# A change to a kernel

A Trainium2 kernel in raw Bass. Each change is traced through the code before it is run; then its result is given, and at the end why.

## The inputs

From the reference program:

~~~python
kernel_name = 'mk_conv_preact_d2_conv_nchw256_49dd4a'
_drawn_inputs = setup_inputs
def setup_inputs(seed: int = 0):
    np.random.seed(seed)
    _w = jnp.asarray
    def _rec_inputs():
        import jax
        import jax.numpy as jnp
        _gk = jax.random.key(seed)
        x = -0.0002023 + 1 * jax.random.normal(jax.random.fold_in(_gk, 1), (8, 256, 56, 56), jnp.float32)
        return x
    x = _rec_inputs()
    def _L0_conv_setup():
        import jax, jax.numpy as jnp
        import numpy as np
        KH, KW = (3, 3)
        PAD = 1
        STRIDE = 1
        IN_CH, OUT_CH = (256, 256)
        SPARSITY = 0.9
        key = jax.random.key(seed)
        kx, kw, km = jax.random.split(key, 3)
        x = jax.random.normal(kx, (8, IN_CH, 56, 56), dtype=jnp.float32)
        in_feats = IN_CH * KH * KW
        w_dense = jax.random.normal(kw, (OUT_CH, in_feats), dtype=jnp.float32) * 0.05
        mask = (jax.random.uniform(km, (OUT_CH, in_feats)) > SPARSITY).astype(jnp.float32)
        weight = w_dense * mask
        return {'x': x, 'weight': weight}
    _L0_conv_all = _L0_conv_setup()
    _L0_conv_in = {k: v for k, v in _L0_conv_all.items() if k in ('weight', )}
    del _L0_conv_all
    def _L1_conv_setup():
        import jax, jax.numpy as jnp
        from jax import lax
        import numpy as np
        WS = 4
        DIM = 8
        HEADS = 32
        TOT = 256
        CIN = 256
        COUT = 256
        NS = 1
        BN_EPS = 1e-05
        def _avg_pool5(x):
            s = lax.reduce_window(x, 0.0, lax.add, (1, 1, 5, 5), (1, 1, 1, 1), [(0, 0), (0, 0), (2, 2), (2, 2)])
            return s / 25.0
        key = jax.random.key(seed)
        k0, k1, k2 = jax.random.split(key, 3)
        B, H, W = (4, 192, 192)
        x = jax.random.normal(k0, (B, CIN, H, W), jnp.float32)
        qkv_w = jax.random.normal(k1, (3 * TOT, CIN), jnp.float32) * 0.02
        proj_w = jax.random.normal(k2, (COUT, TOT * (1 + NS)), jnp.float32) * 0.02
        bn_gamma = jnp.ones((COUT,), jnp.float32)
        bn_beta = jnp.zeros((COUT,), jnp.float32)
        bn_mean = jnp.zeros((COUT,), jnp.float32)
        bn_var = jnp.ones((COUT,), jnp.float32)
        return {'x': x, 'qkv_w': qkv_w, 'proj_w': proj_w, 'bn_gamma': bn_gamma, 'bn_beta': bn_beta, 'bn_mean': bn_mean, 'bn_var': bn_var}
    _L1_conv_all = _L1_conv_setup()
    _L1_conv_in = {k: v for k, v in _L1_conv_all.items() if k in ('qkv_w', 'proj_w', 'bn_gamma', 'bn_beta', 'bn_mean', 'bn_var', )}
    del _L1_conv_all
    return {
        "x": x,
        "L0_conv_weight": _L0_conv_in["weight"],
        "L1_conv_qkv_w": _L1_conv_in["qkv_w"],
        "L1_conv_proj_w": _L1_conv_in["proj_w"],
        "L1_conv_bn_gamma": _L1_conv_in["bn_gamma"],
        "L1_conv_bn_beta": _L1_conv_in["bn_beta"],
        "L1_conv_bn_mean": _L1_conv_in["bn_mean"],
        "L1_conv_bn_var": _L1_conv_in["bn_var"],
    }
def setup_inputs(seed=0):
    import zlib
    import numpy as np
    out = dict(_drawn_inputs(seed))
    spreads = {'L1_conv_bn_gamma': (1.0, 0.6),
     'L1_conv_bn_beta': (0.0, 0.1),
     'L1_conv_bn_mean': (0.0, 0.1),
     'L1_conv_bn_var': (1.0, 0.6)}
    factors = {}
    for name, (base, spread) in spreads.items():
        noise = np.random.default_rng([zlib.crc32(name.encode()), seed]).standard_normal(out[name].shape)
        drawn = base * np.exp(spread * noise) if base else spread * noise
        out[name] = jnp.asarray(drawn.astype(out[name].dtype))
    for name, factor in factors.items():
        out[name] = (out[name] * factor).astype(out[name].dtype)
    return out
~~~

## The kernel

This version passes the check below. Parts that the changes do not touch are left out, as marked.

~~~python
import numpy as np
import concourse.bass as bass
from concourse import mybir
from contextlib import ExitStack
F32 = mybir.dt.float32
F32R = mybir.dt.float32r
ALU = mybir.AluOpType
ACT = mybir.ActivationFunctionType
AXIS = mybir.AxisListType
B, C, H, W = 8, 256, 56, 56
P = 128
KT = C // P
MT = C // P
HW = H * W
TAPS = 3
PADW = W + 2
PRODUCTS = (1, 2, 0, 3)
PARTS = ((0, 0), (0, 1), (1, 0))
PAIRS = W // 2
CONV_H = 14
CONV_CHUNKS = H // CONV_H
CONV_IN = CONV_H + 2
CONV_N = CONV_H * PAIRS
CONV_D = KT * CONV_IN * PAIRS
CONV_STEPS = CONV_CHUNKS * len(PRODUCTS)
ALL_STEPS = B * CONV_STEPS
XP_STEPS = 2 * CONV_CHUNKS - 1
TAPS_K = KT * TAPS * C
WS = 4
TOK = WS * WS
WIN_PER_ROW = W // WS
ROWS = H // WS
ROW_TOK = WIN_PER_ROW * TOK
NWIN = 8
TT = NWIN * TOK
WINDOWS = ROWS * WIN_PER_ROW
TILES = -(-WINDOWS // NWIN)
CHUNKS = 7
CHUNK = HW // CHUNKS
DIM = 8
G = 2 * C // P
QUADS = P // 32
HEADS_Q = 32 // DIM
PLACES = 4
QW = HEADS_Q * (DIM + 1)
HEADS_B = G * HEADS_Q
SLOTS = NWIN + 1
GN_GROUP = C // 32
GN_EPS = 1e-5
BN_EPS = 1e-5
DEN_EPS = 1e-15
POOL_SCALE = 1.0 / 25.0
HEAD_ROWS = ROWS - 2
HEAD = HEAD_ROWS * ROW_TOK
DMA = 16
SET_UP = 5
WARM_GROUP_NORM, WARM_FIRST_TILE, WARM_TILE, WARM_START = 4, 16, 12, 22
CONSTS = 10
BANK_Q = 0
BANK_KV = 1
BANK_O = 2
BANK_A = 4
BANK_G = 2
BANK_IDLE = 3
BANK_C = ((4, 5), (6, 7))
Y0 = 2 * PLACES * QW
def conv_bank(v, mt):
    c, kk = v // len(PRODUCTS) % CONV_CHUNKS, v % len(PRODUCTS)
    if (c, kk) == (0, len(PRODUCTS) - 1):
        return BANK_O + mt
    if (c, kk) == (1, 0):
        return (BANK_Q, BANK_KV)[mt]
    return BANK_C[kk % 2][mt]
def tile_units(t):
    return 2 if (t + 1) * NWIN <= WINDOWS else 1
def parts_of_tile(t):
    first, end = t * NWIN, min((t + 1) * NWIN, WINDOWS)
    while first < end:
        row, col = divmod(first, WIN_PER_ROW)
        n = min(end - first, WIN_PER_ROW - col)
        yield row, col, n, first - t * NWIN
        first += n
STATS_AT = {(1 + (i + 1) // 4, (i + 1) % 4): i for i in range(CHUNKS)}
LOOPED = TILES - 5
FIRST_LOOPED = 1
def gn0_of(img):
    return 2 * img - 1 if img else 0
def gn1_of(img):
    return 2 * img + 2 if img < B - 1 else 2 * img + 1
def build(nc, x, w_conv, w_q, w_kv, w_proj, bn, gavg, pool_m, ident, hmask, vinit, out):
    ctx = ExitStack()
    with ctx:
        def sb(name, shape, dtype=F32):
            return ctx.enter_context(nc.sbuf_tensor(name, shape, dtype))
        def sem(name):
            return ctx.enter_context(nc.semaphore(name))
# ... lines 97 to 140 left out
        ps = ctx.enter_context(nc.psum_tensor("ps", [P, 8, 512], F32))
# ... lines 142 to 168 left out
        vp_raw = sem("vp_raw")
        q_ready = sem("q_ready")
# ... lines 171 to 179 left out
        conv_added = sem("conv_added")
# ... lines 181 to 206 left out
        def xs_row(img, mt, row):
            return xs[:, img % 2, mt, row * ROW_TOK:(row + 1) * ROW_TOK]
        def held(eng, value):
            return value if isinstance(value, int) else eng.to_reg(value)
        @block.sync
        def _(sp):
            def load_x(img, part):
                lo, hi, loaded = ((0, HEAD, x_loaded), (HEAD, HW, x_tail_loaded))[part]
                for kt in range(KT):
                    sp.dma_start(xs[:, img % 2, kt, lo:hi], x[img, kt * P:(kt + 1) * P, lo:hi]).then_inc(loaded, DMA)
            def store_row(b, row):
                t = ((row + 1) * WIN_PER_ROW - 1) // NWIN
                sp.wait_ge(out_ready, b * TILES + t + 1)
                for mt in range(MT):
                    sp.dma_start(out[b, mt * P:(mt + 1) * P, row * ROW_TOK:(row + 1) * ROW_TOK],
                                 xs_row(b, mt, row)).then_inc(stored, DMA)
# ... lines 223 to 234 left out
            sp.wait_ge(x_tail_loaded, KT * DMA)
            sp.wait_ge(w_ready, len(PRODUCTS))
            load_x(1, 0)
            load_x(1, 1)
# ... lines 239 to 246 left out
        def _(pe):
            def keep_warm(n, bank=BANK_IDLE):
                for _ in range(n):
                    nc.tensor.matmul(ps[:, bank, :], wkv[:, 0, 0, 0:P], wkv[:, 0, 0, :], start=True, stop=True)
            def product(v, mt):
                kk = v % len(PRODUCTS)
                k = PRODUCTS[kk]
                if v < len(PRODUCTS):
                    pe.wait_ge(w_ready, kk + 1)
                pe.wait_ge(d_low, v + 1)
                pe.wait_ge(conv_added, 2 * v + mt + 1)
                n = 0
                for part_w, part_d in PARTS:
                    for kt in range(KT):
                        for dy in range(TAPS):
                            d0 = (kt * CONV_IN + dy) * PAIRS
                            last = nc.tensor.matmul(
                                ps[:, conv_bank(v, mt), 0:CONV_N],
                                wc[:, part_w, k, kt * TAPS + dy, mt * P:(mt + 1) * P],
                                dp[:, kk % 2, part_d, d0:d0 + CONV_N],
                                start=(n == 0), stop=(n == len(PARTS) * KT * TAPS - 1))
                            n += 1
                last.then_inc(conv_done, 1)
            def group_sum(n, s):
                pe.wait_ge(gn_in, 2 * n + s + 1)
                src = mv[:, :, 0] if s == 0 else dev[:, 1, :]
                nc.tensor.matmul(ps[:, BANK_G, s * KT:(s + 1) * KT], gav[:], src,
                                 start=True, stop=True).then_inc(gsum_done, 1)
            def keys_values(n, e):
                pe.wait_ge(xh_low, n)
                for i, (part_w, part_x) in enumerate(PARTS):
                    for kt in range(KT):
                        last = nc.tensor.matmul(ps[0:TT, BANK_KV, :], xt[:, part_x, e, kt, :], wkv[:, part_w, kt, :],
                                                start=(i == 0 and kt == 0), stop=(i == len(PARTS) - 1 and kt == KT - 1))
                last.then_inc(kv_done, 1)
            def q_of_tile(e):
                for mt in range(MT):
                    for kt in range(KT):
                        last = nc.tensor.matmul(ps[:, BANK_Q, mt * TT:(mt + 1) * TT],
                                                wq[:, kt, mt * P:(mt + 1) * P], xh[:, e, kt, :],
                                                start=(kt == 0), stop=(kt == KT - 1))
                last.then_inc(q_done, 1)
            def pooled(n):
                pe.wait_ge(kv_low, n)
                for part in range(2):
                    last = nc.tensor.matmul(ps[0:TT, BANK_KV, :], poolm[:], kv_part[:, part, :],
                                            start=(part == 0), stop=(part == 1))
                last.then_inc(pool_done, 1)
            def keys_times_values(h, e, units):
                for gg in range(2):
                    for r in range(units):
                        for q in range(QUADS):
                            k0 = h * C + gg * P + 32 * q
                            v0 = (gg * QUADS + q) * QW
                            last = nc.tensor.matmul(
                                ps[32 * q:32 * q + 32, BANK_A + 2 * h + r, gg * PLACES * QW:(gg + 1) * PLACES * QW],
                                kr[64 * r:64 * r + 64, e, k0:k0 + 32],
                                ve[64 * r:64 * r + 64, e, :, h, v0:v0 + QW], start=True, stop=True)
                last.then_inc(ktv_done, 1)
            def attend(e, units):
                for u in range(units):
                    for g in range(G):
                        for r in range(2):
                            for c in range(4):
                                w = 4 * u + c
                                k0 = ((g % 2) * PLACES + c) * QW
                                last = nc.tensor.matmul(
                                    ps[32 * c:32 * c + 32, BANK_O + r, (u * G + g) * QW:(u * G + g + 1) * QW],
                                    qs[64 * r:64 * r + 64, g, e, w * 32:w * 32 + 32],
                                    kvm[64 * r:64 * r + 64, g // 2, u, k0:k0 + QW],
                                    start=True, stop=True)
                last.then_inc(att_done, 1)
            def project(e, units):
                n = units * TT // 2
                for mt in range(MT):
                    for q in range(QUADS):
                        last = nc.tensor.matmul(ps[:, BANK_A + mt, Y0:Y0 + n],
                                                wp[:, q, mt * P:(mt + 1) * P], at[:, q, e, 0:n],
                                                start=(q == 0), stop=(q == QUADS - 1))
                last.then_inc(proj_done, 1)
            def turn(units):
                for r in range(2):
                    for u in range(units):
                        last = nc.tensor.transpose(ps[:, BANK_O + r, u * P:(u + 1) * P],
                                                   ao[:, (2 * r + u) * P:(2 * r + u + 1) * P], idn[:])
                    last.then_inc(tr_done, 1)
            def tile(T, e, s=None, v=None):
                def is_tile(d):
                    return s is None or 0 <= s + d < TILES
                def units(d):
                    return 2 if s is None else tile_units(s + d)
                n0, n1, n2, n3, n4 = [held(pe, T + d) for d in range(5)]
                masks, own_mask = held(pe, T * 2 + 2), held(pe, T * 2 + 3)
                pe.wait_ge(w_loaded, DMA)
                pe.wait_ge(masked, masks)
                pe.wait_ge(q_ready, n1)
                pe.wait_ge(qp_ready, n1)
                if is_tile(-1):
                    pe.wait_ge(at_ready, n0)
                attend(e, units(0))
                if is_tile(1):
                    pe.wait_ge(w_loaded, DMA)
                    pe.wait_ge(v_ready, n2)
                    if is_tile(-2):
                        pe.wait_ge(y_ready, n0)
                    keys_times_values(0, 1 - e, units(1))
                    pe.wait_ge(w_loaded, DMA)
                    pe.wait_ge(vp_ready, n2)
                    keys_times_values(1, 1 - e, units(1))
                if is_tile(2):
                    pe.wait_ge(q_ready, n2)
                    q_of_tile(e)
                if v is not None and not is_tile(2):
                    if is_tile(1):
                        pe.wait_ge(q_ready, n2)
                        product(v, 0)
                    else:
                        pe.wait_ge(vp_raw, n1)
                        product(v, 1)
                pe.wait_ge(ao_ready, n1)
                turn(units(0))
                if is_tile(2):
                    pooled(n3)
                if is_tile(-1):
                    if is_tile(1):
                        pe.wait_ge(masked, own_mask)
                    else:
                        pe.wait_ge(y_ready, n0)
                    project(1 - e, 2)
                if is_tile(3):
                    pe.wait_ge(xh_low, n4)
                    pe.wait_ge(vp_raw, n3)
                    keys_values(n4, 1 - e)
            def first_keys_times_values(b):
                pe.wait_ge(w_loaded, DMA)
                pe.wait_ge(v_ready, b * TILES + 1)
                keys_times_values(0, 0, 2)
                pe.wait_ge(w_loaded, DMA)
                pe.wait_ge(vp_ready, b * TILES + 1)
                keys_times_values(1, 0, 2)
            def attention(b):
                t0 = b * TILES
                v = (b + 1) * CONV_STEPS + len(PRODUCTS) if b + 1 < B else None
                pe.wait_ge(q_ready, t0 + 1)
                q_of_tile(1)
                if b + 1 == B:
                    first_keys_times_values(b)
                pe.wait_ge(xh_low, t0 + 3)
                pe.wait_ge(vp_raw, t0 + 2)
                keys_values(t0 + 3, 0)
                if b + 1 < B:
                    pe.wait_ge(conv_added, 2 * v + 4)
                for s in range(FIRST_LOOPED):
                    tile(t0 + s, s % 2, s)
                with pe.Fori(0, LOOPED // 2) as i:
                    for e in range(2):
                        tile(t0 + i * 2 + (FIRST_LOOPED + e), (FIRST_LOOPED + e) % 2)
                for s in range(FIRST_LOOPED + LOOPED, TILES):
                    tile(t0 + s, s % 2, s, v)
            def last_tile(b):
                pe.wait_ge(at_ready, (b + 1) * TILES)
                pe.wait_ge(y_ready, (b + 1) * TILES)
                project(0, 1)
            def first_tile(b):
                pe.wait_ge(xh_low, b * TILES + 1)
                keys_values(b * TILES + 1, 0)
                pe.wait_ge(y_ready, b * TILES + 1)
                q_of_tile(0)
            def second_tile(b):
                pe.wait_ge(xh_low, b * TILES + 2)
                pe.wait_ge(vp_raw, b * TILES + 1)
                keys_values(b * TILES + 2, 1)
            def later_chunks(b):
                for c in range(1, CONV_CHUNKS):
                    for kk in range(len(PRODUCTS)):
                        v = b * CONV_STEPS + c * len(PRODUCTS) + kk
                        if b >= 1 and (c, kk) == (1, 0):
                            continue
                        if b >= 1 and (c, kk) == (1, 2):
                            pe.wait_ge(y_ready, b * TILES + 1)
                        product(v, 0)
                        if b >= 1 and (c, kk) == (1, 1):
                            last_tile(b - 1)
                        if b + 1 < B and (c, kk) == (CONV_CHUNKS - 1, 1):
                            group_sum(gn0_of(b + 1), 1)
                        product(v, 1)
                        if b + 1 < B and (c, kk) == (CONV_CHUNKS - 1, 0):
                            group_sum(gn0_of(b + 1), 0)
            def first_chunk(b):
                v = (b + 1) * CONV_STEPS
                product(v, 0)
                group_sum(gn1_of(b), 0)
                product(v, 1)
                group_sum(gn1_of(b), 1)
                product(v + 1, 0)
                product(v + 1, 1)
                first_tile(b)
                product(v + 2, 0)
                pooled(b * TILES + 1)
                product(v + 2, 1)
                second_tile(b)
                product(v + 3, 0)
                pooled(b * TILES + 2)
                pe.wait_ge(conv_added, 2 * (v + 3) + 4)
                first_keys_times_values(b)
                product(v + 3, 1)
            pe.wait_ge(gav_loaded, DMA)
            for s in range(2):
                group_sum(0, s)
            for _ in range(WARM_START):
                nc.tensor.matmul(ps[:, BANK_IDLE, 0:P], gav[:], gav[:], start=True, stop=True)
            for v in range(len(PRODUCTS)):
                for mt in range(MT):
                    product(v, mt)
            pe.wait_ge(att_w_low, 1)
            pe.wait_ge(c_loaded, CONSTS * DMA)
            for b in range(B):
                later_chunks(b)
                if b + 1 < B:
                    first_chunk(b)
                else:
                    group_sum(gn1_of(b), 0)
                    keep_warm(WARM_GROUP_NORM)
# ... lines 470 to 477 left out
                attention(b)
            last_tile(B - 1)
        @block.scalar
        def _(act):
            def root(n):
                act.wait_ge(gn_var, n + 1)
                nc.scalar.activation(dev[:, 3, :], dev[:, 2, :], ACT.Sqrt).then_inc(root_ready, 1)
            def split(v):
                act.wait_ge(d_ready, v + 1)
                if v >= 2:
                    act.wait_ge(conv_done, 2 * v - 2)
                nc.scalar.copy(dp[:, v % 2, 0, :], dt[:, v % 2, :]).then_inc(d_high, 1)
            def split_tile(b, t):
                act.wait_ge(xh_ready, b * TILES + t + 1)
                if t >= 2:
                    act.wait_ge(kv_done, b * TILES + t - 1)
                nc.scalar.copy(xt[:, 0, t % 2], xh[:, t % 2]).then_inc(xh_high, 1)
            def keys_values(b, t):
                act.wait_ge(kv_done, b * TILES + t + 1)
                if t >= 1:
                    act.wait_ge(pool_done, b * TILES + t)
                nc.scalar.copy(kv_part[:, 0, :], ps[0:TT, BANK_KV, :])
                if t >= 2:
                    act.wait_ge(ktv_done, 2 * (b * TILES + t) - 3)
                nc.scalar.activation(kr[:, t % 2, 0:C], ps[0:TT, BANK_KV, 0:C], ACT.Relu)
                for e in range(PLACES):
                    last = nc.scalar.activation(
                        ve[:, t % 2, e, 0].rearrange("p (n m) -> p n m", m=DIM + 1)[:, :, 0:DIM],
                        ps[0:TT, BANK_KV, C:2 * C].rearrange("p (n m) -> p n m", m=DIM),
                        ACT.Copy, scale=vmask[:, e:e + 1])
                last.then_inc(v_ready, 1)
            def pooled_keys_values(b, t):
                act.wait_ge(pool_done, b * TILES + t + 1)
                nc.scalar.activation(kr[:, t % 2, C:2 * C], ps[0:TT, BANK_KV, 0:C], ACT.Relu, scale=POOL_SCALE)
                if b or t:
                    act.wait_ge(vp_ready, b * TILES + t)
                nc.scalar.activation(vpraw[:], ps[0:TT, BANK_KV, C:2 * C], ACT.Copy, scale=POOL_SCALE).then_inc(vp_raw, 1)
            def q_of_tile(b, t):
                act.wait_ge(q_done, b * TILES + t + 1)
                if t >= 1:
                    act.wait_ge(qsum_ready, b * TILES + t)
                nc.scalar.copy(qraw[:], ps[:, BANK_Q, 0:MT * TT]).then_inc(qraw_ready, 1)
                if t >= 2:
                    act.wait_ge(att_done, b * TILES + t - 1)
                for a in range(2):
                    last = nc.scalar.activation(
                        qs[:, 0:MT, t % 2, :].rearrange("p m (w a t) -> p m w a t", a=2, t=TOK)[:, :, :, a, :],
                        ps[:, BANK_Q, 0:MT * TT].rearrange("p (m w t) -> p m w t", m=MT, t=TOK),
                        ACT.Relu, scale=qmask[:, a:a + 1])
                last.then_inc(q_ready, 1)
            def batch_norm(b, t):
                n = tile_units(t) * TT // 2
                act.wait_ge(proj_done, b * TILES + t + 1)
                if t >= 2 or b and t == 0:
                    act.wait_ge(out_ready, b * TILES + t - min(t, 1))
                for mt in range(MT):
                    last = nc.scalar.activation(yb[:, t % 2, mt, 0:n], ps[:, BANK_A + mt, Y0:Y0 + n],
                                                ACT.Identity, bias=bns[:, mt:mt + 1], scale=bni[:, mt:mt + 1])
                last.then_inc(y_ready, 1)
            def turned(b, t):
                n = tile_units(t)
                for r in range(2):
                    act.wait_ge(tr_done, 2 * (b * TILES + t) + r + 1)
                    last = nc.scalar.copy(
                        at[:, 2 * r:2 * r + 2, t % 2, 0:n * 64].rearrange("p a (w t) -> p w a t", t=TOK),
                        ps[:, BANK_O + r, 0:n * P].rearrange("p (w a t) -> p w a t", a=2, t=TOK))
                last.then_inc(at_ready, 1)
            def attention(b):
                for s in range(-1, TILES):
                    if s >= 0:
                        turned(b, s)
                    if 0 <= s < TILES - 2:
                        pooled_keys_values(b, s + 2)
                    if s + 2 < TILES:
                        q_of_tile(b, s + 2)
                    if s >= 1:
                        batch_norm(b, s - 1)
                    if s + 4 < TILES:
                        split_tile(b, s + 4)
                    if s + 3 < TILES:
                        keys_values(b, s + 3)
            def later_chunks(b):
                for c in range(1, CONV_CHUNKS):
                    for kk in range(len(PRODUCTS)):
                        v = b * CONV_STEPS + c * len(PRODUCTS) + kk
                        if b + 1 < B and (c, kk) == (CONV_CHUNKS - 1, 1):
                            root(gn0_of(b + 1))
                        if v + 2 < ALL_STEPS:
                            split(v + 2)
                        if b >= 1 and (c, kk) == (1, 0):
                            batch_norm(b - 1, TILES - 1)
            def first_chunk(b):
                v = (b + 1) * CONV_STEPS
                root(gn1_of(b))
                split(v + 2)
                split_tile(b, 0)
                split_tile(b, 1)
                split(v + 3)
                keys_values(b, 0)
                q_of_tile(b, 0)
                pooled_keys_values(b, 0)
                split(v + 4)
                split_tile(b, 2)
                keys_values(b, 1)
                pooled_keys_values(b, 1)
                split(v + 5)
            act.wait_ge(bn_step, 1)
            nc.scalar.activation(bnt[:, 1, :], bnt[:, 0, :], ACT.Sqrt).then_inc(bn_ready, 1)
            act.wait_ge(w_loaded, DMA)
            for n, k in enumerate((0, 3, 1, 2)):
                if n >= 2:
                    act.wait_ge(w_step, n + 2)
                nc.scalar.copy(wc[:, 0, k], wprod[k]).then_inc(w_high, 1)
            root(0)
            for v in range(2):
                split(v)
            act.wait_ge(c_loaded, CONSTS * DMA)
            nc.scalar.copy(wkv[:, 0], wkv_raw).then_inc(att_w_high, 1)
            nc.scalar.copy(poolm[:], poolm_raw).then_inc(y_ready, 1)
            act.wait_ge(bn_step, 9)
            for v in range(len(PRODUCTS)):
                split(v + 2)
            for b in range(B):
                later_chunks(b)
                if b + 1 < B:
                    first_chunk(b)
                else:
                    root(gn1_of(b))
                    split_tile(b, 0)
                    split_tile(b, 1)
                    keys_values(b, 0)
                    q_of_tile(b, 0)
                    pooled_keys_values(b, 0)
                    split_tile(b, 2)
# ... lines 612 to 616 left out
        def _(dve):
            def step(n, k, ins):
                ins.then_inc(gn_step, 1)
                dve.wait_ge(gn_step, 8 * n + k)
            def channel_stats(n, stats):
                for kt in range(KT):
                    last = nc.vector.bn_aggr(mv[:, kt, :], stats[:, kt, :, :].rearrange("p c s -> p (c s)"))
                last.then_inc(gn_in, 1)
            def group_means(n, dst):
                dve.wait_ge(gn_in, 2 * n + 1)
                dve.wait_ge(gsum_done, 2 * n + 1)
                step(n, 1, nc.vector.tensor_copy(dst[:, 0, :], ps[:, BANK_G, 0:KT]))
                step(n, 2, nc.vector.tensor_tensor(dev[:, 0, :], mv[:, :, 0], dst[:, 0, :], ALU.subtract))
                step(n, 3, nc.vector.tensor_tensor(dev[:, 7, :], dev[:, 0, :], dev[:, 0, :], ALU.mult))
                nc.vector.tensor_tensor(dev[:, 1, :], dev[:, 7, :], mv[:, :, 1], ALU.add).then_inc(gn_in, 1)
            def group_variances(n):
                dve.wait_ge(gsum_done, 2 * n + 2)
                nc.vector.tensor_scalar(dev[:, 2, :], ps[:, BANK_G, KT:2 * KT], GN_EPS, None,
                                        ALU.add).then_inc(gn_var, 1)
            def group_norm_end(n, dst):
                dve.wait_ge(gn_var, n + 1)
                dve.wait_ge(root_ready, n + 1)
                step(n, 4, nc.vector.reciprocal(dev[:, 4, :], dev[:, 3, :]))
                step(n, 5, nc.vector.tensor_tensor(dev[:, 5, :], dev[:, 4, :], dev[:, 2, :], ALU.mult))
                step(n, 6, nc.vector.tensor_tensor(dev[:, 6, :], dev[:, 5, :], dev[:, 3, :], ALU.add))
                step(n, 7, nc.vector.tensor_scalar(dev[:, 7, :], dev[:, 6, :], 0.5, None, ALU.mult))
                step(n, 8, nc.vector.reciprocal(dst[:, 1, :], dev[:, 7, :]))
            def stats_x(img, i):
                for kt in range(KT):
                    last = nc.vector.bn_stats(st0[:, kt, i, :], xs[:, img % 2, kt, i * CHUNK:(i + 1) * CHUNK])
                last.then_inc(st0_done, 1)
            def fill_xp(img, row, rows, to):
                for kt in range(KT):
                    last = nc.vector.tensor_scalar(
                        xp[:, kt, to:to + rows, 1:W + 1],
                        xs[:, img % 2, kt, row * W:(row + rows) * W].rearrange("p (y x) -> p y x", x=W),
                        gn0[:, 0, kt:kt + 1], gn0[:, 1, kt:kt + 1], ALU.subtract, ALU.mult)
                return last
            def xp_of_chunk(img, c):
                if img or c:
                    dve.wait_ge(d_ready, img * CONV_STEPS + c * len(PRODUCTS))
                if c == 0:
                    for col in (0, PADW - 1):
                        nc.vector.memset(xp[:, :, 1:CONV_IN, col], 0.0)
                    nc.vector.memset(xp[:, :, 0, :], 0.0)
                    fill_xp(img, 0, CONV_IN - 1, 1).then_inc(xp_ready, 1)
                else:
                    edge = int(c == CONV_CHUNKS - 1)
                    nc.vector.tensor_copy(xp[:, :, 0:2, :], xp[:, :, CONV_H:CONV_IN, :]).then_inc(xp_ready, 1)
# ... lines 666 to 669 left out
            def product_inputs(v):
                if v >= ALL_STEPS:
                    return
                (img, c), kk = divmod(v // len(PRODUCTS), CONV_CHUNKS), v % len(PRODUCTS)
                if kk == 0:
                    xp_of_chunk(img, c)
                    dve.wait_ge(xp_ready, img * XP_STEPS + c * 2 + 1)
# ... lines 677 to 679 left out
                in0, in1, op = ((d[0], d[2], ALU.subtract), (d[1], d[2], ALU.add),
                                (d[2], d[1], ALU.subtract), (d[1], d[3], ALU.subtract))[PRODUCTS[kk]]
                nc.vector.tensor_tensor(dt[:, v % 2, :].rearrange("p (y x) -> p y x", x=PAIRS),
                                        in0, in1, op).then_inc(d_ready, 1)
            def low_parts(v):
                if v >= ALL_STEPS:
                    return
                dve.wait_ge(d_high, v + 1)
                nc.vector.tensor_tensor(dp[:, v % 2, 1, :], dt[:, v % 2, :], dp[:, v % 2, 0, :].bitcast(F32),
                                        ALU.subtract).then_inc(d_low, 1)
            def add_product(v, mt):
                (img, c), kk = divmod(v // len(PRODUCTS), CONV_CHUNKS), v % len(PRODUCTS)
                k = PRODUCTS[kk]
                dve.wait_ge(conv_done, 2 * v + mt + 1)
                if kk:
                    dve.wait_ge(conv_added, 2 * v + mt + 3)
                pair = xs[:, img % 2, mt, c * (CONV_H * W):(c + 1) * (CONV_H * W)].rearrange("p (n e) -> p n e", e=2)
                for e, op in {0: ((0, ALU.add),), 1: ((0, ALU.add), (1, ALU.add)),
                              2: ((0, ALU.add), (1, ALU.subtract)), 3: ((1, ALU.subtract),)}[k]:
                    last = nc.vector.tensor_tensor(pair[:, :, e], pair[:, :, e],
                                                   ps[:, conv_bank(v, mt), 0:CONV_N], op)
                last.then_inc(conv_added, 1)
                if kk == len(PRODUCTS) - 1:
                    dve.wait_ge(conv_added, 2 * v + mt + 5)
                    for half in range(2):
                        o = c * (CONV_H * W) + half * CONV_N
                        last = nc.vector.bn_stats(st1[:, mt, 2 * c + half, :], xs[:, img % 2, mt, o:o + CONV_N])
                    last.then_inc(st1_done, 1)
            def later_chunks(b):
                for c in range(1, CONV_CHUNKS):
                    for kk in range(len(PRODUCTS)):
                        v = b * CONV_STEPS + c * len(PRODUCTS) + kk
                        at = (c, kk) if b + 1 < B else None
                        low_parts(v + 1)
                        if at == (CONV_CHUNKS - 1, 1):
                            group_means(gn0_of(b + 1), gn0)
                        if at == (CONV_CHUNKS - 1, 2):
                            group_norm_end(gn0_of(b + 1), gn0)
                        product_inputs(v + 2)
                        if at == (CONV_CHUNKS - 1, 0):
                            dve.wait_ge(st0_done, (b + 2) * CHUNKS)
                            channel_stats(gn0_of(b + 1), st0)
                        add_product(v, 0)
                        if at == (CONV_CHUNKS - 1, 1):
                            group_variances(gn0_of(b + 1))
                        add_product(v, 1)
                        if at in STATS_AT:
                            if STATS_AT[at] == 0:
                                dve.wait_ge(x_loaded, (b + 2) * (KT * DMA))
# ... lines 729 to 731 left out
            def first_chunk(b):
                v = (b + 1) * CONV_STEPS
                n = gn1_of(b)
                dve.wait_ge(st1_done, (b + 1) * (CONV_CHUNKS * MT))
                channel_stats(n, st1)
                low_parts(v + 1)
                group_means(n, gn1)
                product_inputs(v + 2)
                add_product(v, 0)
                group_variances(n)
                add_product(v, 1)
                group_norm_end(n, gn1)
                normalize_tile(b, 0)
                low_parts(v + 2)
                tile_low(b, 0)
                normalize_tile(b, 1)
                product_inputs(v + 3)
                tile_low(b, 1)
                add_product(v + 1, 0)
                add_product(v + 1, 1)
                low_parts(v + 3)
                kv_low_part(b, 0)
                product_inputs(v + 4)
                add_product(v + 2, 0)
                normalize_tile(b, 2)
                add_product(v + 2, 1)
                tile_low(b, 2)
                low_parts(v + 4)
                kv_low_part(b, 1)
                product_inputs(v + 5)
                add_product(v + 3, 0)
                mask(b, 0, 0)
                mask(b, 0, 1)
                pooled_q(b, 0)
                add_product(v + 3, 1)
            def normalize_tile(b, t):
                if t >= 2:
                    dve.wait_ge(q_done, b * TILES + t - 1)
                    dve.wait_ge(xh_high, b * TILES + t - 1)
                for row, col, n, first in parts_of_tile(t):
                    for kt in range(KT):
                        last = nc.vector.tensor_scalar(
                            xh[:, t % 2, kt, first * TOK:(first + n) * TOK].rearrange("p (w r c) -> p w r c", r=WS, c=WS),
                            xs_row(b, kt, row).rearrange("p (r w c) -> p w r c", r=WS, c=WS)[:, col:col + n],
                            gn1[:, 0, kt:kt + 1], gn1[:, 1, kt:kt + 1], ALU.subtract, ALU.mult)
                last.then_inc(xh_ready, 1)
            def tile_low(b, t):
                dve.wait_ge(xh_high, b * TILES + t + 1)
                nc.vector.tensor_tensor(xt[:, 1, t % 2], xh[:, t % 2], xt[:, 0, t % 2].bitcast(F32),
                                        ALU.subtract).then_inc(xh_low, 1)
            def kv_low_part(b, t):
                dve.wait_ge(v_ready, b * TILES + t + 1)
                nc.vector.tensor_tensor(kv_part[:, 1, :], ps[0:TT, BANK_KV, :], kv_part[:, 0, :].bitcast(F32),
                                        ALU.subtract).then_inc(kv_low, 1)
            def weights(b, t):
                n = tile_units(t) * HEADS_B
                o = ps[0:TT, BANK_O:BANK_O + 2, 0:n * (DIM + 1)].rearrange("p r (h m) -> p r h m", m=DIM + 1)
                dve.wait_ge(att_done, b * TILES + t + 1)
                nc.vector.tensor_scalar(den[:, :, 0:n], o[:, :, :, DIM], DEN_EPS, None, ALU.add).then_inc(den_ready, 1)
                dve.wait_ge(den_ready, b * TILES + t + 1)
                nc.vector.reciprocal(rcp[:, :, 0:n], den[:, :, 0:n]).then_inc(rcp_ready, 1)
            def outputs(b, t):
                n = tile_units(t) * HEADS_B
                o = ps[0:TT, BANK_O:BANK_O + 2, 0:n * (DIM + 1)].rearrange("p r (h m) -> p r h m", m=DIM + 1)
                dve.wait_ge(rcp_ready, b * TILES + t + 1)
                if t >= 1:
                    dve.wait_ge(tr_done, 2 * (b * TILES + t))
                nc.vector.tensor_tensor(
                    ao[:].rearrange("p (r h m) -> p r h m", r=2, m=DIM)[:, :, 0:n, :], o[:, :, :, 0:DIM],
                    rcp[:, :, 0:n].unsqueeze(3).to_broadcast([TT, 2, n, DIM]),
                    ALU.mult).then_inc(ao_ready, 1)
            def mask(b, t, h):
                n = tile_units(t)
                dve.wait_ge(ktv_done, 2 * (b * TILES + t) + h + 1)
                nc.vector.tensor_tensor(
                    kvm[:, h, 0:n].rearrange("p r (g c) -> p r g c", g=2),
                    ps[:, BANK_A + 2 * h:BANK_A + 2 * h + n, 0:2 * PLACES * QW].rearrange("p r (g c) -> p r g c", g=2),
                    hm4[:].unsqueeze(1).unsqueeze(1).to_broadcast([P, n, 2, PLACES * QW]),
                    ALU.mult).then_inc(masked, 1)
            def pooled_q(b, t):
                dve.wait_ge(qsum_ready, b * TILES + t + 1)
                if t >= 2:
                    dve.wait_ge(att_done, b * TILES + t - 1)
                for a in range(2):
                    last = nc.vector.tensor_scalar(
                        qs[:, MT:G, t % 2, :].rearrange("p m (w a t) -> p m w a t", a=2, t=TOK)[:, :, :, a, :],
                        qsum[:].rearrange("p (m w t) -> p m w t", m=MT, t=TOK),
                        qmaskp[:, a:a + 1], 0.0, ALU.mult, ALU.max)
                last.then_inc(qp_ready, 1)
            def attention(b):
                normalize_tile(b, 3)
                tile_low(b, 3)
                for s in range(TILES):
                    weights(b, s)
                    outputs(b, s)
                    if s + 2 < TILES:
                        kv_low_part(b, s + 2)
                    if s + 1 < TILES:
                        mask(b, s + 1, 0)
                        mask(b, s + 1, 1)
                        pooled_q(b, s + 1)
                    if s + 4 < TILES:
                        normalize_tile(b, s + 4)
                        tile_low(b, s + 4)
            nc.vector.memset(ve[:], 0.0).then_inc(set_up, 1)
            for q in range(QUADS):
                nc.vector.memset(qmask[32 * q:32 * q + 32, q % 2:q % 2 + 1], 1.0)
                nc.vector.memset(qmask[32 * q:32 * q + 32, 1 - q % 2:2 - q % 2], 0.0)
                nc.vector.memset(qmaskp[32 * q:32 * q + 32, q % 2:q % 2 + 1], POOL_SCALE)
                last = nc.vector.memset(qmaskp[32 * q:32 * q + 32, 1 - q % 2:2 - q % 2], 0.0)
            last.then_inc(set_up, 1)
            dve.wait_ge(bn_loaded, DMA)
            nc.vector.tensor_scalar(bnt[:, 0, :], bnp[:, 3, :], BN_EPS, None, ALU.add).then_inc(bn_step, 1)
            dve.wait_ge(bn_step, 1)
            dve.wait_ge(bn_ready, 1)
            nc.vector.reciprocal(bnt[:, 2, :], bnt[:, 1, :]).then_inc(bn_step, 1)
            dve.wait_ge(bn_step, 2)
# ... lines 849 to 851 left out
            dve.wait_ge(bn_step, 4)
            nc.vector.tensor_scalar(bnt[:, 5, :], bnt[:, 4, :], 0.5, None, ALU.mult).then_inc(bn_step, 1)
            dve.wait_ge(bn_step, 5)
            nc.vector.reciprocal(bnt[:, 2, :], bnt[:, 5, :]).then_inc(bn_step, 1)
# ... lines 856 to 861 left out
            for k in range(4):
                nc.vector.memset(dev[:, k, :], 0.0).then_inc(conv_added, 1)
            def w_do(n, ins):
                ins.then_inc(w_step, 1)
                dve.wait_ge(w_step, n)
# ... lines 867 to 869 left out
            w_do(2, nc.vector.tensor_tensor(gsum, wouter, g1, ALU.add))
            w_do(3, nc.vector.tensor_scalar(gsum, gsum, 0.5, None, ALU.mult))
            w_do(4, nc.vector.tensor_tensor(g1, wouter, g1, ALU.subtract))
            w_do(5, nc.vector.tensor_scalar(g1, g1, 0.5, None, ALU.mult))
            def taps_low(k):
                dve.wait_ge(w_high, len(PRODUCTS))
                nc.vector.tensor_tensor(wc[:, 1, k], wprod[k], wc[:, 0, k].bitcast(F32),
                                        ALU.subtract).then_inc(w_ready, 1)
            taps_low(PRODUCTS[0])
            dve.wait_ge(x_loaded, KT * DMA)
            for c in range(CHUNKS):
# ... lines 881 to 883 left out
            dve.wait_ge(st0_done, CHUNKS)
            dve.wait_ge(conv_added, 4)
            channel_stats(0, st0)
            group_means(0, gn0)
# ... lines 888 to 890 left out
            product_inputs(1)
            low_parts(0)
            for k in PRODUCTS[1:]:
                taps_low(k)
            dve.wait_ge(att_w_high, 1)
# ... lines 896 to 911 left out
            last.then_inc(set_up, 1)
            for v in range(len(PRODUCTS)):
                low_parts(v + 1)
                product_inputs(v + 2)
                for mt in range(MT):
                    add_product(v, mt)
            for b in range(B):
                later_chunks(b)
# ... lines 920 to 940 left out
        def _(pool):
# ... lines 942 to 969 left out
            def spread_pooled(b, t):
                pool.wait_ge(vp_raw, b * TILES + t + 1)
                if b == 0 and t == 0:
                    pool.wait_ge(set_up, SET_UP)
                nc.gpsimd.tensor_tensor(
                    ve[:, t % 2, :, 1].rearrange("p e (n m) -> p e n m", m=DIM + 1)[:, :, :, 0:DIM],
                    vpraw[:].rearrange("p (n m) -> p n m", m=DIM).unsqueeze(1).to_broadcast([TT, PLACES, C // DIM, DIM]),
                    vmask[:].unsqueeze(2).unsqueeze(3).to_broadcast([TT, PLACES, C // DIM, DIM]),
                    ALU.mult).then_inc(vp_ready, 1)
            def add_tile(b, t):
                pool.wait_ge(y_ready, b * TILES + t + 2)
                for row, col, n, first in parts_of_tile(t):
                    for mt in range(MT):
                        xrow = xs_row(b, mt, row).rearrange("p (r w c) -> p w r c", r=WS, c=WS)[:, col:col + n]
                        last = nc.gpsimd.tensor_tensor(
                            xrow, yb[:, t % 2, mt, first * TOK:(first + n) * TOK].rearrange("p (w r c) -> p w r c", r=WS, c=WS),
                            xrow, ALU.add)
                last.then_inc(out_ready, 1)
# ... lines 988 to 999 left out
def kernel(x, L0_conv_weight, L1_conv_qkv_w, L1_conv_proj_w, L1_conv_bn_gamma, L1_conv_bn_beta,
           L1_conv_bn_mean, L1_conv_bn_var):
    import concourse.bacc as bacc
    from concourse.bass_utils import run_bass_kernel_spmd
    def channels_first(w, split):
        return np.ascontiguousarray(w.reshape((split, P) + w.shape[1:]).swapaxes(0, 1))
    conv = channels_first(np.asarray(L0_conv_weight).reshape(C, C, TAPS * TAPS).transpose(1, 2, 0), KT)
# ... lines 1007 to 1027 left out
    args = [nc.dram_tensor(n, a.shape, F32, kind="ExternalInput").ap() for n, a in arrays.items()]
    out = nc.dram_tensor("out", (B, C, H, W), F32, kind="ExternalOutput").ap()
# ... lines 1030 to 1033 left out
~~~

## The check

Each version is built for the chip and then run in the instruction-level simulator with its race detector on. The run must end, and the outputs must be finite and agree with the reference within bounds. A version can fail by a data race, a semaphore race, a deadlock, NaN or inf, wrong values, a read of memory that it has not written, or a refusal by the build. The simulator fills memory that was never written with NaN and refuses most reads of bytes that still belong to an earlier tile. The race detector takes semaphore waits and drains, with what follows from them, as order. Queue order serves between TensorE's matmuls and transposes, except in the row-tile case below; on another engine it does not order a compute instruction's write after an earlier compute instruction's read, whatever the distance. It also counts as data races, when nothing orders them, two engines on one PSUM bank and 32-partition quadrant, reads included; two matmuls from different row tiles of one tiling mode into one bank and quadrant; and two Pool instructions in which different Q7 cores both read or both write the same 16 partitions, the cores being counted from each operand's start partition. A wait on an engine's compute instruction covers its earlier compute instructions. Most reads of SBUF or PSUM bytes last written under another tensor's name are refused, padding included.

## Change 1, to the kernel above

~~~diff
--- before.py
+++ after.py
@@ -66,10 +66,12 @@
 Y0 = 2 * PLACES * QW
 def conv_bank(v, mt):
     c, kk = v // len(PRODUCTS) % CONV_CHUNKS, v % len(PRODUCTS)
+    if v < CONV_STEPS:
+        return BANK_C[kk % 2][mt]
     if (c, kk) == (0, len(PRODUCTS) - 1):
-        return BANK_O + mt
+        return (BANK_O, BANK_Q)[mt]
     if (c, kk) == (1, 0):
-        return (BANK_Q, BANK_KV)[mt]
+        return (BANK_KV, BANK_Q)[mt]
     return BANK_C[kk % 2][mt]
 def tile_units(t):
     return 2 if (t + 1) * NWIN <= WINDOWS else 1
@@ -353,26 +355,33 @@
                     pe.wait_ge(w_loaded, DMA)
                     pe.wait_ge(vp_ready, n2)
                     keys_times_values(1, 1 - e, units(1))
-                if is_tile(2):
+                half = None if v is None else {0: (v - 1, 1), TILES - 3: (v, 0), TILES - 2: (v, 1),
+                                               TILES - 1: (v + 1, 0)}.get(s)
+                if half and s == 0:
+                    pe.wait_ge(q_ready, n2)
+                    product(*half)
+                elif is_tile(2):
                     pe.wait_ge(q_ready, n2)
                     q_of_tile(e)
-                if v is not None and not is_tile(2):
-                    if is_tile(1):
-                        pe.wait_ge(q_ready, n2)
-                        product(v, 0)
-                    else:
-                        pe.wait_ge(vp_raw, n1)
-                        product(v, 1)
+                elif half:
+                    pe.wait_ge(q_ready, n2 if is_tile(1) else n1)
+                    product(*half)
                 pe.wait_ge(ao_ready, n1)
                 turn(units(0))
                 if is_tile(2):
                     pooled(n3)
+                if half and s == 0:
+                    pe.wait_ge(conv_added, 2 * v + 4)
+                    q_of_tile(e)
                 if is_tile(-1):
                     if is_tile(1):
                         pe.wait_ge(masked, own_mask)
                     else:
                         pe.wait_ge(y_ready, n0)
                     project(1 - e, 2)
+                if half and s == TILES - 3:
+                    pe.wait_ge(vp_raw, n3)
+                    product(*half)
                 if is_tile(3):
                     pe.wait_ge(xh_low, n4)
                     pe.wait_ge(vp_raw, n3)
@@ -395,9 +404,9 @@
                 pe.wait_ge(vp_raw, t0 + 2)
                 keys_values(t0 + 3, 0)
                 if b + 1 < B:
-                    pe.wait_ge(conv_added, 2 * v + 4)
+                    pe.wait_ge(conv_added, 2 * v + 3)
                 for s in range(FIRST_LOOPED):
-                    tile(t0 + s, s % 2, s)
+                    tile(t0 + s, s % 2, s, v)
                 with pe.Fori(0, LOOPED // 2) as i:
                     for e in range(2):
                         tile(t0 + i * 2 + (FIRST_LOOPED + e), (FIRST_LOOPED + e) % 2)
@@ -422,11 +431,12 @@
                         v = b * CONV_STEPS + c * len(PRODUCTS) + kk
                         if b >= 1 and (c, kk) == (1, 0):
                             continue
-                        if b >= 1 and (c, kk) == (1, 2):
+                        if b >= 1 and (c, kk) == (1, 1):
+                            product(v, 1)
+                            last_tile(b - 1)
                             pe.wait_ge(y_ready, b * TILES + 1)
+                            continue
                         product(v, 0)
-                        if b >= 1 and (c, kk) == (1, 1):
-                            last_tile(b - 1)
                         if b + 1 < B and (c, kk) == (CONV_CHUNKS - 1, 1):
                             group_sum(gn0_of(b + 1), 1)
                         product(v, 1)
@@ -449,7 +459,6 @@
                 pooled(b * TILES + 2)
                 pe.wait_ge(conv_added, 2 * (v + 3) + 4)
                 first_keys_times_values(b)
-                product(v + 3, 1)
             pe.wait_ge(gav_loaded, DMA)
             for s in range(2):
                 group_sum(0, s)
@@ -544,6 +553,8 @@
                 last.then_inc(at_ready, 1)
             def attention(b):
                 for s in range(-1, TILES):
+                    if s == 1 and b + 1 < B:
+                        split((b + 1) * CONV_STEPS + len(PRODUCTS) + 1)
                     if s >= 0:
                         turned(b, s)
                     if 0 <= s < TILES - 2:
@@ -580,7 +591,6 @@
                 split_tile(b, 2)
                 keys_values(b, 1)
                 pooled_keys_values(b, 1)
-                split(v + 5)
             act.wait_ge(bn_step, 1)
             nc.scalar.activation(bnt[:, 1, :], bnt[:, 0, :], ACT.Sqrt).then_inc(bn_ready, 1)
             act.wait_ge(w_loaded, DMA)
@@ -710,7 +720,8 @@
                     for kk in range(len(PRODUCTS)):
                         v = b * CONV_STEPS + c * len(PRODUCTS) + kk
                         at = (c, kk) if b + 1 < B else None
-                        low_parts(v + 1)
+                        if b == 0 or (c, kk) != (1, 0):
+                            low_parts(v + 1)
                         if at == (CONV_CHUNKS - 1, 1):
                             group_means(gn0_of(b + 1), gn0)
                         if at == (CONV_CHUNKS - 1, 2):
@@ -763,7 +774,6 @@
                 mask(b, 0, 0)
                 mask(b, 0, 1)
                 pooled_q(b, 0)
-                add_product(v + 3, 1)
             def normalize_tile(b, t):
                 if t >= 2:
                     dve.wait_ge(q_done, b * TILES + t - 1)
@@ -821,15 +831,20 @@
             def attention(b):
                 normalize_tile(b, 3)
                 tile_low(b, 3)
+                v = (b + 1) * CONV_STEPS + len(PRODUCTS)
                 for s in range(TILES):
                     weights(b, s)
                     outputs(b, s)
+                    if s == 2 and b + 1 < B:
+                        low_parts(v + 1)
                     if s + 2 < TILES:
                         kv_low_part(b, s + 2)
                     if s + 1 < TILES:
                         mask(b, s + 1, 0)
                         mask(b, s + 1, 1)
                         pooled_q(b, s + 1)
+                    if s == 0 and b + 1 < B:
+                        add_product(v - 1, 1)
                     if s + 4 < TILES:
                         normalize_tile(b, s + 4)
                         tile_low(b, s + 4)
~~~

### Trace

1. Hunks in order.
- `conv_bank`: image 0 (`v < CONV_STEPS`) always uses banks 4-7; chunk 0 kk 3 uses banks (2, 0); chunk 1 kk 0 uses (1, 0).
- PE `tile`: halves of products at s = 0, 22, 23, 24; at s = 0 `q_of_tile` moves behind `pooled`.
- PE `attention`: the wait drops from `2 * v + 4` to `2 * v + 3`; `v` now reaches tile 0.
- PE `later_chunks`: for b >= 1 at (1,1) only half 1 runs, then `last_tile`, then the `y_ready` wait moved from (1,2).
- PE `first_chunk`: loses `product(v + 3, 1)`.
- ACT: `split` of chunk 1 kk 1 moves from `first_chunk` to attention s == 1.
- DVE: `low_parts` of that step moves from `later_chunks` (1,0) to attention s == 2; `add_product(v + 3, 1)` moves to attention s == 0.

2. Numbers: TILES = 25, CONV_STEPS = 16, LOOPED = 20, so tiles 0 and 21-24 are static. With b = 0, t0 = 0 and v = 20; v-1 = 19 is chunk 0 kk 3. Four `conv_added` increments precede the adds, so add (u, mt) brings it to 2u+mt+5. Product (u, mt) waits for 2u+mt+1, which is add (u-2, mt).

3. Are image 0's banks free? v = 3 now takes banks 6,7, last used by v = 1; v = 4 takes 4,5, last used by v = 2. `pe.wait_ge(conv_added, 2 * v + mt + 1)` names exactly the add two steps before, and `add_product` calls the same `conv_bank`. The bank change is consistent there.

4. Does attend of tile 0 overwrite an unread product? Product (19,0) lies in bank 2; add (19,0) gives 2*19+5 = 43 = `2 * v + 3`. Half 1 no longer uses bank 3. The lowered wait is enough, and DVE meets it in `first_chunk` before the masks. Earlier group sums in bank 2 are read by `group_variances`, ahead of adds that product (19,0) waits for (39, add (17,0)).

5. Bank 0 in tile 0. PE has issued `q_of_tile(1)` for tile 1. `pe.wait_ge(q_ready, n2)` waits for 2, the last ACT read of bank 0 for tile 1 (the qraw copy precedes it on ACT). Product (19,1) then writes bank 0. `q_of_tile(e)` for tile 2 comes after `conv_added` 44, which is add (19,1) exactly. ACT's next read of bank 0 waits for `q_done` 3, behind that. The Trainium skill names simultaneous access to one bank and quadrant a collision; these waits separate PE, ACT and DVE.

6. Can tile 0 stall? PE issues attend, both key-value halves of tile 1, product (19,1), turn, pooled, then waits for 44. DVE reaches `add_product(19,1)` after `weights(0)`, `outputs(0)`, `kv_low_part(2)`, mask(1,·) and `pooled_q(1)`.
- `kv_low_part(2)` needs ACT `keys_values(2)`, done at s = -1; its `kv_done` 3 was issued before tile 0 and its `ktv_done` 1 in `first_chunk`.
- mask(1,1) needs `ktv_done` 4, issued in tile 0 before the product.
- `pooled_q(1)` depends on tile 1's qraw through Pool; the `pool_q` lines are partly left out, and the printed producer, `q_of_tile(b, 1)` at s = -1, does not depend on the new work.
- Product (19,1) needs `d_low` 20, from `low_parts(v + 3)` in `first_chunk`, and `conv_added` 40, met.
- `normalize_tile(4)` needs `q_done` 3, but follows the add on DVE, so nothing in the add waits for it.
The chain has an end.

7. Add (19,1) internals: `conv_done` 40 is product (19,1). The kk wait 2*19+1+3 = 42 is add (18,1), so the read-modify-write of the same `xs` pair is ordered. Before bn_stats the wait is 44, its own increment. `st1` for the prior image was consumed at the head of `first_chunk`, with later DVE waits covering it. `xs[:, img % 2]` is image 1's half; Pool's `add_tile` works on image 0's half.

8. The dp slot of step 21 (slot 1). Product (19,1) still reads slot 1 in tile 0, so an early split would overwrite it. `split` at ACT s == 1 waits `conv_done` 2*21-2 = 40: that product. `d_ready` 22 comes from `product_inputs(v + 5)` in `first_chunk`, unmoved. DVE `low_parts(21)` waits `d_high` 22. Could ACT never get to s == 1? Its s = 0 items need turn(0), pooled(2), q of tile 2, tile 4's normalization and `keys_values(3)`; all follow step 6. Order of `d_high` and `d_low` stays 20, 21, 22. The internal waits of `product_inputs` are partly left out; its calls keep their place relative to the reads of the dt slot.

9. Looped tiles pass `v=None`, so `half` is None and the body is as before. For b = 7, v is None at s = 0, and `elif is_tile(2)` runs the q matmuls. At s = 21 `get` gives None too. No register-held value enters a product.

10. s = 22 (T = 22): q of tile 24 is issued, pooled of tile 24 waits `kv_low` 25, then `pe.wait_ge(vp_raw, n3)` waits 25, ACT's last bank 1 read for tile 24. Product (20,0) then writes bank 1; no further keys_values follows in this image, as `is_tile(3)` is false. Its `d_low` 21 was raised in `first_chunk`.

11. s = 23: `q_ready` n2 = 25 is tile 24's q, so bank 0 is free for product (20,1); add (19,1) there was already waited for. s = 24: product (21,0) goes to bank 6. The entry wait `masked` 2*24+2 = 50 covers every mask read of banks 4-7. `project` uses banks 4,5. `d_low` 22 came at DVE s == 2 and `conv_added` 43 is met, so PE does not hang there.

12. `later_chunks(1)`: PE skips (1,0), then product (21,1) in bank 7, free by masked 50, with `conv_added` 44 met. `last_tile(0)` waits `at_ready` 25 and `y_ready` 25 (one setup increment plus tiles 0-23). ACT runs `split(22)`, whose `conv_done` 42 and `d_ready` 23 are attainable, then `batch_norm` of tile 24, bringing `y_ready` to 26. PE then starts product (22,0) in bank 4 after that read. The moved wait holds nothing that batch norm needs: `proj_done` is already issued.

13. DVE in `later_chunks(1)` skips `low_parts(21)` at (1,0), already done; at (1,1) it does 22. Adds (20,0), (20,1), (21,0) follow conv_done order. Banks 1 and 0 are next written in `first_chunk(1)`, far behind PE waits on later adds, so those reads are ordered. At b = 0 the first image keeps both halves and `low_parts` at (1,0).

14. Weighing: no fault emerges. The riskiest access is product (19,1) in bank 0 between the q matmuls of tiles 1 and 2; it is closed by `pe.wait_ge(q_ready, n2)` before it and `pe.wait_ge(conv_added, 2 * v + 4)` after it. The early split is closed by `act.wait_ge(conv_done, 2 * v - 2)`. The forecast is a pass, with the unprinted DVE and Pool lines as the remaining doubt.

Verdict before the run: it passes the check (chance of passing: 88 in 100).

### Result

The version passed the check. It also gave the right result on a Trainium2 chip.

## Why change 1 passed

A near version failed with a data race:

~~~text
PsumBankConflict: PSUM bank conflict (core 0): DVE READ(ps) and the earlier PE WRITE(ps) both use PSUM bank 0, partitions 0-31, and nothing orders them: the earlier instruction is PE instruction #187 and engine DVE is only synchronized with PE instructions through #168.
Prior Instruction I-671 :  PE Matmult wait:S[conv_added]>=10 out=[dt.float32@ps_set:[[4096, 128], [1, 392]]] in=[dt.float32r@dp_set:[[3584, 128], [1, 392]], dt.float32r@wc_set+1664:[[12288, 128], [1, 128]]] start_tensor_calc=True stop_tensor_calc=False tile_size=(128, 128) tile_position=(0, 0) 
[cut]
~~~

From that version to this one:

~~~diff
--- before.py
+++ after.py
@@ -67,4 +67,6 @@
 def conv_bank(v, mt):
     c, kk = v // len(PRODUCTS) % CONV_CHUNKS, v % len(PRODUCTS)
+    if v < CONV_STEPS:
+        return BANK_C[kk % 2][mt]
     if (c, kk) == (0, len(PRODUCTS) - 1):
         return (BANK_O, BANK_Q)[mt]
~~~

Image 0's second convolution half after the bank renaming is where this breaks most easily. For chunk 0 kk 3 and chunk 1 kk 0, the lines of `conv_bank` below `if v < CONV_STEPS:` now give half 1 the same bank, `BANK_Q` = 0. The wait in `product` is `2 * v + mt + 1`, which names the add two steps earlier, so consecutive products must not share a bank unless something else orders them.

The near version lacked `if v < CONV_STEPS:`. Its PE instruction waits for `conv_added` >= 10, writes bank 0 and reads weights at +1664 (k = 1, mt = 1): that is product (4, 1). Value 10 is add (2, 1), while add (3, 1), which reads bank 0, gives 12. The message cuts the DVE instruction, but #168 plus one 18-matmul product puts #187 at the first matmul of product (4, 1), so the reader is likely `add_product(3, 1)`. With the guard, image 0 alternates banks 4,5 and 6,7, for which the two-step wait suffices.

Later images do share bank 0, but there tile 0 holds `pe.wait_ge(conv_added, 2 * v + 4)`, add (19, 1) for image 1, before the next q matmuls and the next product in that bank. The kernel before the change used banks 3 and 1 for these two halves. The rule, from the Trainium skill's PSUM page and the message: one bank and quadrant must not be used by two engines unordered.

The trace in hindsight. The forecast was right. Step 3 decided image 0: banks 6,7 at v = 3 and 4,5 at v = 4, each covered by the add two steps earlier. Steps 5 and 7 decided later images: bank 0 is held until `conv_added` 44. Step 14 ranked product (19, 1) riskiest and did not ask what image 0 would do without the guard; the near version shows that race. Steps 6 and 8 rested partly on left-out lines of `pool_q` and `product_inputs`; the pass settles those doubts for this version.

To carry over. When a change renames the PSUM banks of pipelined products, check every pair of successive products that lands in one bank against how many steps back the producer's wait reaches, separately for the first image, which has no attention tiles and their waits in between.
